# Move the second layer's inner normalisation of y from the Vector engine to the Scalar engine, with GpSimd preparing the per-token shift

A Trainium2 kernel in raw Bass, reviewed for correctness before it was run.

## The reference

~~~python
import numpy as np
import jax
import jax.numpy as jnp
def _softmax(x, axis=-1):
    return jax.nn.softmax(x, axis=axis)
def _gelu(x):
    return jax.nn.gelu(x, approximate=True)
def _silu(x):
    return jax.nn.silu(x)
def _sigmoid(x):
    return jax.nn.sigmoid(x)
def _layernorm(x, axis=-1, eps=1e-05):
    m = jnp.mean(x, axis=axis, keepdims=True)
    v = jnp.var(x, axis=axis, keepdims=True)
    return (x - m) / jnp.sqrt(v + eps)
def _scatter_add(tgt, idx, src, axis=0):
    return tgt.at[idx].add(src)
def _segment_sum(src, seg, n):
    return jax.ops.segment_sum(src, seg, n)
kernel_name = 'mk_cond_seq_d2_seqx_r4_335717'
def setup_inputs(seed: int=0):
    np.random.seed(seed)
    _w = jnp.asarray
    def _rec_inputs():
        import jax
        import jax.numpy as jnp
        _rk = jax.random.key(seed)
        x = 7.22e-05 + 1 * jax.random.normal(jax.random.fold_in(_rk, 1), (4, 512, 256), jnp.float32)
        _lenS = 512 - jax.random.randint(jax.random.fold_in(_rk, 7), (4,), 0, max(1, 512 // 4) + 1, jnp.int32)
        _lenS2 = 512 - jax.random.randint(jax.random.fold_in(_rk, 8), (4,), 0, max(1, 512 // 4) + 1, jnp.int32)
        cond_2048 = 0.00782532 + 1.00527 * jax.random.normal(jax.random.fold_in(_rk, 11), (4, 512), jnp.float32)
        _validS = jnp.arange(512)[None, :] < _lenS[:, None]
        _validS2 = jnp.arange(512)[None, :] < _lenS2[:, None]
        _causal = jnp.tril(jnp.ones((512, 512), dtype=bool))
        mask_BxSx1_fk1 = jnp.where(jnp.ones((4, 512, 1), dtype=bool), 1.0, 0.0).astype(jnp.float32)
        mask_BxS_ff1 = jnp.where(jnp.ones((4, 512), dtype=bool), 1.0, 0.0).astype(jnp.float32)
        return (x, cond_2048, mask_BxSx1_fk1, mask_BxS_ff1)
    x, cond_2048, mask_BxSx1_fk1, mask_BxS_ff1 = _rec_inputs()
    def _L0_cond_setup():
        import jax, jax.numpy as jnp
        import numpy as np
        B, T, D, H, TE = (4, 512, 256, 8, 512)
        EPS = 1e-05
        def _ln(x, w, b):
            m = jnp.mean(x, axis=-1, keepdims=True)
            v = jnp.mean((x - m) ** 2, axis=-1, keepdims=True)
            return (x - m) * jax.lax.rsqrt(v + EPS) * w + b
        key = jax.random.key(seed)
        ks = jax.random.split(key, 16)
        s = 0.02
        inp = {'x': jax.random.normal(ks[0], (B, T, D), jnp.float32), 'emb': jax.random.normal(ks[1], (B, TE), jnp.float32), 'src_mask': (jax.random.uniform(ks[2], (B, T, 1)) > 0.2).astype(jnp.float32), 'num_head': H, 'ln_w': jnp.ones((D,), jnp.float32), 'ln_b': jnp.zeros((D,), jnp.float32), 'Wq': jax.random.normal(ks[3], (D, D), jnp.float32) * s, 'bq': jnp.zeros((D,), jnp.float32), 'Wk': jax.random.normal(ks[4], (D, D), jnp.float32) * s, 'bk': jnp.zeros((D,), jnp.float32), 'Wv': jax.random.normal(ks[5], (D, D), jnp.float32) * s, 'bv': jnp.zeros((D,), jnp.float32), 'W_emb': jax.random.normal(ks[6], (TE, 2 * D), jnp.float32) * s, 'b_emb': jnp.zeros((2 * D,), jnp.float32), 'ln2_w': jnp.ones((D,), jnp.float32), 'ln2_b': jnp.zeros((D,), jnp.float32), 'W_out': jax.random.normal(ks[7], (D, D), jnp.float32) * s, 'b_out': jnp.zeros((D,), jnp.float32)}
        return inp
    _L0_cond_all = _L0_cond_setup()
    _L0_cond_in = {k: v for k, v in _L0_cond_all.items() if k in ('ln_w', 'ln_b', 'Wq', 'bq', 'Wk', 'bk', 'Wv', 'bv', 'W_emb', 'b_emb', 'ln2_w', 'ln2_b', 'W_out', 'b_out')}
    del _L0_cond_all
    def _L1_cond_setup():
        import jax, jax.numpy as jnp
        import numpy as np
        B, T, D, H, TE = (8, 256, 256, 16, 512)
        LN_EPS = 1e-05
        def layer_norm(x, w, b):
            m = jnp.mean(x, axis=-1, keepdims=True)
            v = jnp.var(x, axis=-1, keepdims=True)
            return (x - m) / jnp.sqrt(v + LN_EPS) * w + b
        key = jax.random.key(seed)
        ks = jax.random.split(key, 8)
        s = lambda k, sh: jax.random.normal(k, sh, jnp.float32) * 0.02
        return dict(x=jax.random.normal(ks[0], (B, T, D), jnp.float32), emb=jax.random.normal(ks[1], (B, TE), jnp.float32), src_mask=jnp.ones((B, T), jnp.float32), norm_w=jnp.ones((D,), jnp.float32), norm_b=jnp.zeros((D,), jnp.float32), q_w=s(ks[2], (D, D)), q_b=jnp.zeros((D,), jnp.float32), k_w=s(ks[3], (D, D)), k_b=jnp.zeros((D,), jnp.float32), v_w=s(ks[4], (D, D)), v_b=jnp.zeros((D,), jnp.float32), emb_w=s(ks[5], (TE, 2 * D)), emb_b=jnp.zeros((2 * D,), jnp.float32), sb_norm_w=jnp.ones((D,), jnp.float32), sb_norm_b=jnp.zeros((D,), jnp.float32), out_w=s(ks[6], (D, D)), out_b=jnp.zeros((D,), jnp.float32))
    _L1_cond_all = _L1_cond_setup()
    _L1_cond_in = {k: v for k, v in _L1_cond_all.items() if k in ('norm_w', 'norm_b', 'q_w', 'q_b', 'k_w', 'k_b', 'v_w', 'v_b', 'emb_w', 'emb_b', 'sb_norm_w', 'sb_norm_b', 'out_w', 'out_b')}
    del _L1_cond_all
    return {'x': x, 'cond_2048': cond_2048, 'mask_BxSx1_fk1': mask_BxSx1_fk1, 'mask_BxS_ff1': mask_BxS_ff1, 'L0_cond_ln_w': _L0_cond_in['ln_w'], 'L0_cond_ln_b': _L0_cond_in['ln_b'], 'L0_cond_Wq': _L0_cond_in['Wq'], 'L0_cond_bq': _L0_cond_in['bq'], 'L0_cond_Wk': _L0_cond_in['Wk'], 'L0_cond_bk': _L0_cond_in['bk'], 'L0_cond_Wv': _L0_cond_in['Wv'], 'L0_cond_bv': _L0_cond_in['bv'], 'L0_cond_W_emb': _L0_cond_in['W_emb'], 'L0_cond_b_emb': _L0_cond_in['b_emb'], 'L0_cond_ln2_w': _L0_cond_in['ln2_w'], 'L0_cond_ln2_b': _L0_cond_in['ln2_b'], 'L0_cond_W_out': _L0_cond_in['W_out'], 'L0_cond_b_out': _L0_cond_in['b_out'], 'L1_cond_norm_w': _L1_cond_in['norm_w'], 'L1_cond_norm_b': _L1_cond_in['norm_b'], 'L1_cond_q_w': _L1_cond_in['q_w'], 'L1_cond_q_b': _L1_cond_in['q_b'], 'L1_cond_k_w': _L1_cond_in['k_w'], 'L1_cond_k_b': _L1_cond_in['k_b'], 'L1_cond_v_w': _L1_cond_in['v_w'], 'L1_cond_v_b': _L1_cond_in['v_b'], 'L1_cond_emb_w': _L1_cond_in['emb_w'], 'L1_cond_emb_b': _L1_cond_in['emb_b'], 'L1_cond_sb_norm_w': _L1_cond_in['sb_norm_w'], 'L1_cond_sb_norm_b': _L1_cond_in['sb_norm_b'], 'L1_cond_out_w': _L1_cond_in['out_w'], 'L1_cond_out_b': _L1_cond_in['out_b']}
def reference(x, cond_2048, mask_BxSx1_fk1, mask_BxS_ff1, L0_cond_ln_w, L0_cond_ln_b, L0_cond_Wq, L0_cond_bq, L0_cond_Wk, L0_cond_bk, L0_cond_Wv, L0_cond_bv, L0_cond_W_emb, L0_cond_b_emb, L0_cond_ln2_w, L0_cond_ln2_b, L0_cond_W_out, L0_cond_b_out, L1_cond_norm_w, L1_cond_norm_b, L1_cond_q_w, L1_cond_q_b, L1_cond_k_w, L1_cond_k_b, L1_cond_v_w, L1_cond_v_b, L1_cond_emb_w, L1_cond_emb_b, L1_cond_sb_norm_w, L1_cond_sb_norm_b, L1_cond_out_w, L1_cond_out_b):
    import jax
    import jax.numpy as jnp
    def _L0_cond_ref(x, emb, src_mask, num_head, ln_w, ln_b, Wq, bq, Wk, bk, Wv, bv, W_emb, b_emb, ln2_w, ln2_b, W_out, b_out):
        import jax, jax.numpy as jnp
        import numpy as np
        B, T, D, H, TE = (4, 512, 256, 8, 512)
        EPS = 1e-05
        def _ln(x, w, b):
            m = jnp.mean(x, axis=-1, keepdims=True)
            v = jnp.mean((x - m) ** 2, axis=-1, keepdims=True)
            return (x - m) * jax.lax.rsqrt(v + EPS) * w + b
        b, t, d = x.shape
        h = num_head
        dh = d // h
        xn = _ln(x, ln_w, ln_b)
        q = xn @ Wq + bq
        k = xn @ Wk + bk + (1.0 - src_mask) * -1000000.0
        q = jax.nn.softmax(q.reshape(b, t, h, dh), axis=-1)
        k = jax.nn.softmax(k.reshape(b, t, h, dh), axis=1)
        v = ((xn @ Wv + bv) * src_mask).reshape(b, t, h, dh)
        att = jnp.einsum('bnhd,bnhl->bhdl', k, v)
        y = jnp.einsum('bnhd,bhdl->bnhl', q, att).reshape(b, t, d)
        emb_out = (jax.nn.silu(emb) @ W_emb + b_emb)[:, None, :]
        scale, shift = jnp.split(emb_out, 2, axis=2)
        hh = _ln(y, ln2_w, ln2_b) * (1.0 + scale) + shift
        hh = jax.nn.silu(hh) @ W_out + b_out
        return x + hh
    def _L1_cond_ref(x, emb, src_mask, norm_w, norm_b, q_w, q_b, k_w, k_b, v_w, v_b, emb_w, emb_b, sb_norm_w, sb_norm_b, out_w, out_b):
        import jax, jax.numpy as jnp
        import numpy as np
        B, T, D, H, TE = (8, 256, 256, 16, 512)
        LN_EPS = 1e-05
        def layer_norm(x, w, b):
            m = jnp.mean(x, axis=-1, keepdims=True)
            v = jnp.var(x, axis=-1, keepdims=True)
            return (x - m) / jnp.sqrt(v + LN_EPS) * w + b
        Bx, Tx, Dx = x.shape
        xn = layer_norm(x, norm_w, norm_b)
        q = (xn @ q_w + q_b).reshape(Bx, Tx, H, -1)
        k = (xn @ k_w + k_b).reshape(Bx, Tx, H, -1)
        att = jnp.einsum('bnhl,bmhl->bnmh', q, k)
        mask = src_mask.reshape(Bx, 1, Tx, 1)
        att = att + (1.0 - mask) * -1000000.0
        att = jax.nn.softmax(att, axis=2)
        v = ((xn @ v_w + v_b) * src_mask[:, :, None]).reshape(Bx, Tx, H, -1)
        y = jnp.einsum('bnmh,bmhl->bnhl', att, v).reshape(Bx, Tx, Dx)
        e = jax.nn.silu(emb) @ emb_w + emb_b
        scale, shift = jnp.split(e[:, None, :], 2, axis=2)
        h = layer_norm(y, sb_norm_w, sb_norm_b) * (1.0 + scale) + shift
        h = jax.nn.silu(h) @ out_w + out_b
        return x + h
    x = _L0_cond_ref(x, cond_2048, mask_BxSx1_fk1, 8, L0_cond_ln_w, L0_cond_ln_b, L0_cond_Wq, L0_cond_bq, L0_cond_Wk, L0_cond_bk, L0_cond_Wv, L0_cond_bv, L0_cond_W_emb, L0_cond_b_emb, L0_cond_ln2_w, L0_cond_ln2_b, L0_cond_W_out, L0_cond_b_out)
    x = _L1_cond_ref(x, cond_2048, mask_BxS_ff1, L1_cond_norm_w, L1_cond_norm_b, L1_cond_q_w, L1_cond_q_b, L1_cond_k_w, L1_cond_k_b, L1_cond_v_w, L1_cond_v_b, L1_cond_emb_w, L1_cond_emb_b, L1_cond_sb_norm_w, L1_cond_sb_norm_b, L1_cond_out_w, L1_cond_out_b)
    return x
_drawn_inputs = setup_inputs
def setup_inputs(seed=0):
    import zlib
    import numpy as np
    out = dict(_drawn_inputs(seed))
    spreads = {'L0_cond_ln_w': (1.0, 0.6),
     'L0_cond_ln_b': (0.0, 0.1),
     'L0_cond_bq': (0.0, 0.8),
     'L0_cond_bk': (0.0, 0.8),
     'L0_cond_bv': (0.0, 0.1),
     'L0_cond_b_emb': (0.0, 0.1),
     'L0_cond_ln2_w': (1.0, 0.2),
     'L0_cond_ln2_b': (0.0, 0.44),
     'L0_cond_b_out': (0.0, 0.1),
     'L1_cond_norm_w': (1.0, 0.536),
     'L1_cond_norm_b': (0.0, 0.1),
     'L1_cond_q_b': (0.0, 0.8),
     'L1_cond_k_b': (0.0, 0.8),
     'L1_cond_v_b': (0.0, 0.1),
     'L1_cond_emb_b': (0.0, 0.275),
     'L1_cond_sb_norm_w': (1.0, 0.2),
     'L1_cond_sb_norm_b': (0.0, 0.415),
     'L1_cond_out_b': (0.0, 0.1)}
    factors = {'L0_cond_Wq': 8.0, 'L0_cond_Wk': 8.0, 'L1_cond_q_w': 3.001, 'L1_cond_k_w': 2.886}
    for name, (base, spread) in spreads.items():
        noise = np.random.default_rng([zlib.crc32(name.encode()), seed]).standard_normal(out[name].shape)
        drawn = base * np.exp(spread * noise) if base else spread * noise
        out[name] = jnp.asarray(drawn.astype(out[name].dtype))
    for name, factor in factors.items():
        out[name] = (out[name] * factor).astype(out[name].dtype)
    return out
~~~

## The kernel before

This version passed the check below.

Parts that the change does not touch are left out, as marked.

~~~python
from contextlib import ExitStack
import numpy as np
import concourse.bass as bass
from concourse import mybir
P = 128
B, T, D, TE = 4, 512, 256, 512
NT = T // P
KT = D // P
H0, DH0 = 8, 32
H1, DH1 = 16, 16
G, HG = 4, 4
EPS = 1e-5
MASKED = 1.0e6
N_COLS = 46
SPLIT = 6 * DH1
R_MASK = SPLIT
R_MAX = R_MASK + 3
K_MAX = R_MAX
K_EXP = R_MAX + 2
PROBS = 2
PLACES_Q = (slice(0, 3), slice(3, 5), slice(5, 6))
PLACES_K = (slice(1, 6, 2), slice(2, 5, 2), slice(0, 1))
F32 = mybir.dt.float32
BF16 = mybir.dt.bfloat16
ALU = mybir.AluOpType
ACT = mybir.ActivationFunctionType
AX = mybir.AxisListType
class Signal:
    def __init__(self, sem, per_batch):
        self.sem, self.per_batch = sem, per_batch
    def at(self, b, k):
        return b * self.per_batch + k
class Chain:
    def __init__(self, engine, steps, b):
# ... lines 35 to 39 left out
def build(nc, a, out):
    with ExitStack() as ctx:
        def sb(name, shape, dt=F32):
            return ctx.enter_context(nc.sbuf_tensor(name, shape, dt))
        def sem(name):
            return ctx.enter_context(nc.semaphore(name))
        def counted(name, per_batch):
            return Signal(sem(name), per_batch)
        consts = sb("consts", [P, 2 * P + B + 2])
        ident = consts[:, 0:P]
# ... lines 50 to 63 left out
        b_emb = cols[:, 16:24].rearrange("p (i o) -> p i o", o=4)
        bias_col_in = cols[:, 24:30].rearrange("p (i f) -> p i f", f=KT)
        cond = cols[:, 30:46].rearrange("p (c b) -> p c b", b=B)
        ln_b_wide = sb("ln_b_wide", [P, 2, KT, P])
        bias_col = sb("bias_col", [P, 3, KT])
        vec = sb("vec", [P, 5 * D])
        bias_qv0_in = vec[:, 0:2 * D]
        bias_v1_in = vec[:, 2 * D:3 * D]
        bias_out = vec[:, 3 * D:5 * D].rearrange("p (i d) -> p i d", i=2)
        bias_qv0 = sb("bias_qv0", [P, 2 * D])
        bias_v1 = sb("bias_v1", [P, D])
        cond_tanh = sb("cond_tanh", [P, TE // P, B])
        cond_t = sb("cond_t", [P, TE // P, 32])
        emb = sb("emb", [P, 2, 4, B])
        emb_s1 = sb("emb_s1", [P, 2, KT, B])
        emb_t = sb("emb_t", [P, 2, KT, B])
        by_batch = sb("by_batch", [P, 16, B])
        film = by_batch[:, 0:8, :].rearrange("p (i c f) b -> p i c f b", i=2, c=2)
        minus_half = sb("minus_half", [P, NT])
        eps_col = sb("eps_col", [P, NT])
        x = sb("x", [P, B, NT, D])
        xn = [sb("xn_in", [P, NT, D]), sb("xn_mid", [P, NT, D])]
        xn_t = [sb(f"xn_t{i}", [P, KT, T]) for i in range(2)]
        stats = [sb(f"stats{i}", [P, NT, 6]) for i in range(2)]
        mean_var = [sb(f"mean_var{i}", [P, NT, 2]) for i in range(2)]
        var_eps = [sb(f"var_eps{i}", [P, NT]) for i in range(2)]
        rstd = [sb(f"rstd{i}", [P, NT]) for i in range(2)]
        spare = sb("spare", [P, 8])
        film_now = sb("film_now", [P, 2 * KT])
        mask_now = sb("mask_now", [P, NT])
        half_h = sb("half_h", [P, KT, T])
        tanh_h = sb("tanh_h", [P, KT, T])
        y = sb("y", [P, NT, D])
        mask1_part = sb("mask1_part", [B, 3, T], BF16)
        qk = sb("qk", [P, KT, 2, T])
        qk_rest = sb("qk_rest", [P, KT, 2, T])
        qk_part = sb("qk_part", [P, 3, KT, 2, T], BF16)
        w_emb = [v.rearrange("p (c n) -> p c n", c=TE // P) for v in (
            qk[:, :, :, :].rearrange("p f s t -> p (f s t)"),
            qk_part[:, 0:2, :, :, :].rearrange("p a f s t -> p (a f s t)").bitcast(F32))]
        cond_part, bias_part = tanh_h, half_h[:, 0, 0:D]
        mask1_wide = qk_rest[0:B, :, :, :].rearrange("p f s t -> p (f s) t")
        mask1_rows, mask1_rest = mask1_wide[:, 0, :], mask1_wide[:, 1:4, :]
        q_stack = sb("q_stack", [P, H1, T], BF16)
        k_stack = sb("k_stack", [P, H1, T], BF16)
        v_sum = sb("v_sum", [P, NT, D])
        v1 = sb("v1", [P, NT, H1, 32])
        row_max = sb("row_max", [P, G, NT, HG])
        max_rest = sb("max_rest", [P, G, NT, HG])
        max_part = sb("max_part", [P, G, NT, 2, HG], BF16)
        max_row = sb("max_row", [2 * HG, G, T], BF16)
        o_sb = sb("o_sb", [P, 2, T])
        o_rec = sb("o_rec", [P, G, NT, HG])
        probs_room = probs[:, :, :, :].rearrange("p a b t -> p (a b t)")
        in_probs = lambda at, n: probs_room[:, at * T:(at + n) * T]
# ... lines 119 to 131 left out
        ps = ctx.enter_context(nc.psum_tensor("ps", [P, 8, 512], F32))
        scratch = nc.dram_tensor("scratch", (KT, 2, SPLIT, P // DH1, T), BF16, kind="Internal").ap()
        mask1_scratch = nc.dram_tensor("mask1_scratch", (B, 3, T), BF16, kind="Internal").ap()
        SCORES = 0
        MAXIMA = 3
        OUTPUT = 5
        TURNED = 6
        SIDE = 7
# ... lines 140 to 148 left out
        stats_ready = [counted(f"stats_ready{i}", 1) for i in range(4)]
        rstd_ready = [counted(f"rstd_ready{i}", 1) for i in range(4)]
        xn_ready = [counted(f"xn_ready{i}", NT) for i in range(4)]
        tp_ready = [counted(f"tp_ready{i}", KT) for i in range(4)]
        xnt_ready = [counted(f"xnt_ready{i}", KT) for i in range(2)]
# ... lines 154 to 180 left out
        part1_ready = counted("part1_ready", KT)
        part2_ready = counted("part2_ready", KT)
        part_kept = [counted(f"part_kept{f}", 6 * 16) for f in range(KT)]
        stack_loaded = [counted(f"stack_loaded{g}", 3 * 16) for g in range(G)]
        v_ps = counted("v_ps", 2)
        v_sum_ready = counted("v_sum_ready", 2)
        v1_ready = counted("v1_ready", NT)
        a_ps = counted("a_ps", G * HG * NT)
        a_read = counted("a_read", G * HG * NT)
        max_part_ready = counted("max_part_ready", G)
        max_row_ps = counted("max_row_ps", G)
        max_row_ready = counted("max_row_ready", G)
        max_loaded = [counted(f"max_loaded{g}", 2 * 16) for g in range(G)]
        s_ps = counted("s_ps", G * NT * HG)
        probs_ready = counted("probs_ready", G * NT * HG)
        probs_used = counted("probs_used", G * NT)
        o_copied = counted("o_copied", G)
        o_tp_ps = counted("o_tp_ps", G)
        y1_done = counted("y1_done", G)
        stored = counted("stored", 16)
        dve_a = counted("dve_a", 7)
        dve_b = counted("dve_b", 5)
        dve_pre = counted("dve_pre", 1)
        dve_att = counted("dve_att", 2 * G)
        norm_y = counted("norm_y", G)
        dve_post = counted("dve_post", 2)
        mask_now_ready = counted("mask_now_ready", 1)
        pool_norm = [counted(f"pool_norm{i}", 1) for i in range(4)]
        SETUP_POOL = 4
        STEPS = G * NT
        tail = {name: sem(f"tail_{name}") for name in ("sum", "stats", "var", "rstd", "xn", "tp", "half", "tanh", "silu", "out", "x")}
        half_of = lambda j: slice(j * T // 2, (j + 1) * T // 2)
        OUT_BANKS = (4, SIDE)
        XN_POST, OUT_AT = (5, 6), (9, 10)
        PRE_AT = {1: ("xn", 0), 2: ("xn", 1), 3: ("qk", 0), 4: ("qk", 1), 7: ("qk", 2), 8: ("qk", 3), 11: ("v", 0), 12: ("v", 1)}
        SECOND_PART = {6: 0, 10: 1}
        FIRST_PRE_AT = {1: ("qk", 2), 2: ("qk", 3), 3: ("v", 0), 4: ("v", 1)}
        FIRST_SECOND_PART = {4: 1}
        FIRST_MAXIMA = 4
        block = ctx.enter_context(nc.Block())
        rows = lambda v: v.rearrange("(c p) n -> p c n", p=P)
        tokens_of = lambda b: x[:, bass.ds(b, 1), :, :].rearrange("p a n d -> p (a n) d")
        def first(b):
            return isinstance(b, int) and b == 0
        TURN_AT, ATT_AT, Y_AT, NORM_AT, XN_AT, SILU_AT, LAST_AT = 0, 1, 2, 3, 4, 5, 6
        EARLY_BANK = 5
        def layer0(engine, stage_a, both):
            stage_a(0)
            with engine.Fori(0, B - 2) as b:
                both(b)
            both(B - 2, early=True)
        def maxima_at(pre, att_b, s):
            if att_b is None:
                if FIRST_MAXIMA <= s < FIRST_MAXIMA + HG + 2:
                    return (pre, *divmod(s - FIRST_MAXIMA, HG))
                return (None, 0, 0)
            g, m = divmod(s + 2 + NT, HG)
            if g < G:
                return (att_b, g, m)
            return (pre, g - G, m)
        def piece(pre, s):
            return (FIRST_PRE_AT if first(pre) else PRE_AT).get(s, (None, 0))
        def rows_turned_at(pre, att_b, s):
            if att_b is None:
                return (pre if s == FIRST_MAXIMA + HG else None, 0)
            if s % NT != 2:
                return (None, 0)
            return (att_b, s // NT + 1) if s // NT + 1 < G else (pre, 0)
        def layer1(engine, turn, last_b, last_post):
            turn(0, None, None, last_b)
# ... lines 251 to 256 left out
        def _(sp):
# ... lines 258 to 310 left out
            def turn(pre, att_b, post, beside=lambda s: None):
# ... lines 312 to 320 left out
                if pre is not None:
                    keep(pre, 0, 1)
                    keep(pre, 0, 2)
                    if att_b is None:
                        sp.wait_ge(s_mask_kept, 16)
                        sp.wait_ge(s_setup_pool, SETUP_POOL)
                    else:
                        sp.wait_ge(s_ps.sem, s_ps.at(att_b, NT * HG))
                    load_stack(pre, 0)
# ... lines 330 to 336 left out
                    keep(pre, 1, 1)
                    keep(pre, 1, 2)
                if post is not None:
                    sp.wait_ge(x_ready[1].sem, x_ready[1].at(post, 2))
                    sp.dma_start(out[post].rearrange("(n p) d -> p n d", p=P), tokens_of(post)).then_inc(stored.sem, 16)
                if pre is not None:
                    if att_b is not None:
                        sp.wait_ge(s_ps.sem, s_ps.at(att_b, 3 * NT * HG))
                    load_stack(pre, 2)
                    load_max(pre, 0)
            def last_post():
                for j in range(2):
                    sp.wait_ge(tail["x"], j + 1)
                    sp.dma_start(out[B - 1, j * T // 2:(j + 1) * T // 2].rearrange("(n p) d -> p n d", p=P),
                                 x[:, B - 1, 2 * j:2 * j + 2, :]).then_inc(s_last, 16)
            layer1(sp, turn, lambda s: None, last_post)
            sp.wait_ge(stored.sem, stored.at(B - 2, 16))
            sp.wait_ge(s_last, 2 * 16)
        @block.gpsimd
        def _(pool):
            k0 = [0]
            def link(instruction):
                k0[0] += 1
                instruction.then_inc(s_setup_pool, 1)
                pool.wait_ge(s_setup_pool, k0[0])
            link(nc.gpsimd.memset(minus_half[:, :], -0.5))
            link(nc.gpsimd.memset(eps_col[:, :], EPS))
            def clear():
                link(nc.gpsimd.memset(q_stack[SPLIT:P, :, :], 1.0))
                link(nc.gpsimd.memset(k_stack[SPLIT:P, :, :], 1.0))
                assert k0[0] == SETUP_POOL
                pool.wait_ge(loaded["masks"], 2 * 16)
                link(nc.gpsimd.tensor_scalar(mask1_rest[:, 0, :], mask1_rows, 1.0, MASKED, ALU.subtract, ALU.mult))
                link(nc.gpsimd.tensor_copy(mask1_part[:, 0, :], mask1_rest[:, 0, :]))
                link(nc.gpsimd.tensor_tensor(mask1_rest[:, 1, :], mask1_rest[:, 0, :], mask1_part[:, 0, :], ALU.subtract))
                link(nc.gpsimd.tensor_copy(mask1_part[:, 1, :], mask1_rest[:, 1, :]))
                link(nc.gpsimd.tensor_tensor(mask1_rest[:, 2, :], mask1_rest[:, 1, :], mask1_part[:, 1, :], ALU.subtract))
                nc.gpsimd.tensor_copy(mask1_part[:, 2, :], mask1_rest[:, 2, :]).then_inc(s_mask_parts, 1)
            def norm(i, b):
                m = i % 2
                pool.wait_ge(stats_ready[i].sem, stats_ready[i].at(b, 1))
                nc.gpsimd.tensor_tensor(var_eps[m][:, :], mean_var[m][:, :, 1], eps_col[:, :], ALU.add).then_inc(pool_norm[i].sem, 1)
                pool.wait_ge(pool_norm[i].sem, pool_norm[i].at(b, 1))
                nc.gpsimd.tensor_tensor(rstd[m][:, :], var_eps[m][:, :], minus_half[:, :], ALU.pow).then_inc(rstd_ready[i].sem, 1)
            def plus_bias(layer, b):
                pool.wait_ge(xn_ready[2 * layer].sem, xn_ready[2 * layer].at(b, NT))
                nc.gpsimd.tensor_tensor(spare[:, 4:5], eps_col[:, 0:1], eps_col[:, 0:1], ALU.add)
                nc.gpsimd.tensor_tensor(tokens_of(b), tokens_of(b), bias_out[:, layer:layer + 1, :].to_broadcast([P, NT, D]),
                                        ALU.add).then_inc(plus_ready[layer].sem, 1)
            def split(b, f):
                pool.wait_ge(part0_ready.sem, part0_ready.at(b, f + 1))
                nc.gpsimd.tensor_tensor(qk_rest[:, f, :, :], qk[:, f, :, :], qk_part[:, 0, f, :, :], ALU.subtract
                                        ).then_inc(rest_ready.sem, 1)
                pool.wait_ge(part1_ready.sem, part1_ready.at(b, f + 1))
                nc.gpsimd.tensor_tensor(qk_part[:, 2, f, :, :], qk_rest[:, f, :, :], qk_part[:, 1, f, :, :], ALU.subtract
                                        ).then_inc(part2_ready.sem, 1)
            def stage_a(b):
                norm(0, b)
                pool.wait_ge(loaded["vectors"], 16)
                plus_bias(0, b)
                pool.wait_ge(plus_ready[0].sem, plus_ready[0].at(b, 1))
                clear()
                pool.wait_ge(loaded["x_rest"], 16)
            def both(b, early=False):
                norm(0, b + 1)
                plus_bias(0, b + 1)
                if early:
                    norm(2, 0)
                norm(1, b)
                if early:
                    split(0, 0)
            layer0(pool, stage_a, both)
            def last_b(s):
                if s == Y_AT:
# ... lines 411 to 423 left out
            def last_post():
                for j in range(2):
                    two = slice(2 * j, 2 * j + 2)
                    pool.wait_ge(tail["stats"], j + 1)
                    nc.gpsimd.tensor_tensor(var_eps[1][:, two], mean_var[1][:, two, 1], eps_col[:, two], ALU.add).then_inc(tail["var"], 1)
                    pool.wait_ge(tail["var"], j + 1)
                    nc.gpsimd.tensor_tensor(rstd[1][:, two], var_eps[1][:, two], minus_half[:, two], ALU.pow).then_inc(tail["rstd"], 1)
                    pool.wait_ge(tail["rstd"], j + 1)
            layer1(pool, turn, last_b, last_post)
        @block.scalar
        def _(act):
            act.wait_ge(loaded["cols"], 16)
            nc.scalar.activation(cond_tanh[:, :, :], cond, ACT.Tanh, scale=0.5).then_inc(s_tanh_c, 1)
            def take_xn_t(layer, b, f, bank):
                act.wait_ge(tp_ready[2 * layer].sem, tp_ready[2 * layer].at(b, f + 1))
                nc.scalar.copy(xn_t[layer][:, f, :], ps[:, bank, :]).then_inc(xnt_ready[layer].sem, 1)
            def modulate(layer, b, f, bank):
                act.wait_ge(tp_ready[2 * layer + 1].sem, tp_ready[2 * layer + 1].at(b, f + 1))
                nc.scalar.activation(half_h[:, f, :], ps[:, bank, :], ACT.Identity, bias=film_now[:, KT + f:KT + f + 1],
                                     scale=film_now[:, f:f + 1]).then_inc(half_ready[layer].sem, 1)
            def tanh(layer, b):
                act.wait_ge(half_ready[layer].sem, half_ready[layer].at(b, KT))
                nc.scalar.activation(tanh_h[:, :, :], half_h[:, :, :], ACT.Tanh).then_inc(tanh_ready[layer].sem, 1)
            def take_qk(b, f, side, bank):
                act.wait_ge(qk_ps.sem, qk_ps.at(b, 2 * f + side + 1))
                nc.scalar.activation(qk[:, f, side, :], ps[:, bank, :], ACT.Identity, bias=bias_col[:, 1 + side, f:f + 1]
                                     ).then_inc(qk_ready.sem, 1)
            def first_part(b, f):
# ... lines 452 to 493 left out
            def both(b, early=False):
# ... lines 495 to 497 left out
                if early:
                    take_xn_t(1, 0, 0, EARLY_BANK)
                modulated(b, (4, 6) if early else (4, 5))
                if early:
                    take_xn_t(1, 0, 1, EARLY_BANK)
# ... lines 503 to 511 left out
            def last_b(s):
                if s == TURN_AT:
                    b_take(B - 1, 0, 2)
                if s == XN_AT:
                    modulated(B - 1, (0, 1))
            def exponential(b, s, hh):
                u = HG * s + hh
                act.wait_ge(s_ps.sem, s_ps.at(b, u + 1))
                if s >= PROBS:
                    act.wait_ge(probs_used.sem, probs_used.at(b, s - PROBS + 1))
                elif not first(b):
                    act.wait_ge(probs_used.sem, probs_used.at(b - 1, STEPS + s - PROBS + 1))
                nc.scalar.activation(probs[:, s % PROBS, hh, :], ps[:, SCORES + u % 3, :], ACT.Exp
                                     ).then_inc(probs_ready.sem, 1)
            def take_max_row(b, g):
# ... lines 527 to 531 left out
            def mask_v(b, n):
# ... lines 533 to 537 left out
                nc.scalar.activation(v1[:, n, :, 0:DH1], v_sum[:, n, :].rearrange("p (h l) -> p h l", l=DH1), ACT.Copy,
                                     scale=mask_now[:, n:n + 1]).then_inc(v1_ready.sem, 1)
            def take_o(b, g):
                act.wait_ge(probs_used.sem, probs_used.at(b, NT * (g + 1)))
                if g >= 2:
                    act.wait_ge(o_tp_ps.sem, o_tp_ps.at(b, g - 1))
                elif not first(b):
                    act.wait_ge(o_tp_ps.sem, o_tp_ps.at(b - 1, G + g - 1))
                nc.scalar.copy(o_sb[:, g % 2, :], ps[:, OUTPUT, :]).then_inc(o_copied.sem, 1)
            def read_side(pre, post, s):
                if post is not None and s in XN_POST:
                    modulate(1, post, XN_POST.index(s), SIDE)
                    if s == XN_POST[-1]:
                        tanh(1, post)
                if pre is not None:
                    what, k = piece(pre, s)
                    if what == "xn":
                        take_xn_t(1, pre, k, SIDE)
                    if what == "qk":
                        take_qk(pre, k // 2, k % 2, SIDE)
                        if k % 2 == 1:
                            first_part(pre, k // 2)
                    seconds = FIRST_SECOND_PART if first(pre) else SECOND_PART
                    if s in seconds:
                        second_part(pre, seconds[s])
            def turn(pre, att_b, post, beside=lambda s: None):
                for s in range(STEPS):
                    beside(s)
                    for hh in range(HG):
                        if att_b is not None:
                            exponential(att_b, s, hh)
                        if hh == 0:
                            read_side(pre, post, s - 1)
                        if hh == 2 and att_b is not None and s in (4, 8, 12):
                            take_o(att_b, s // NT - 1)
                        if hh == 2 and post is not None and s == 0:
                            take_o(post, G - 1)
                        row_b, row_g = rows_turned_at(pre, att_b, s)
                        if hh == 2 and row_b is not None:
                            take_max_row(row_b, row_g)
                        if hh == 2 and pre is not None and s >= STEPS - 2:
                            mask_v(pre, s - (STEPS - 2))
                        if hh == 3 and att_b is not None and s <= 1:
                            mask_v(att_b, 2 + s)
            def last_post():
                take_o(B - 1, G - 1)
                for j in range(2):
                    for f in range(KT):
                        act.wait_ge(tail["tp"], KT * j + f + 1)
                        nc.scalar.activation(half_h[:, f, half_of(j)], ps[:, KT * j + f, 0:T // 2], ACT.Identity,
                                             bias=film_now[:, KT + f:KT + f + 1], scale=film_now[:, f:f + 1]
                                             ).then_inc(tail["half"], 1)
                    act.wait_ge(tail["half"], KT * (j + 1))
                    nc.scalar.activation(tanh_h[:, :, half_of(j)], half_h[:, :, half_of(j)], ACT.Tanh).then_inc(tail["tanh"], 1)
            layer1(act, turn, last_b, last_post)
        @block.vector
        def _(dve):
            k0 = [0]
            def link(instruction):
                k0[0] += 1
                instruction.then_inc(s_setup_dve, 1)
                dve.wait_ge(s_setup_dve, k0[0])
            def weights0():
# ... lines 601 to 603 left out
                dve.wait_ge(s_tanh_c, 1)
                link(nc.vector.memset(cond_t[:, :, :], 0.0))
                now = cond_t[:, :, 0:B]
                link(nc.vector.scalar_tensor_tensor(now, cond_tanh[:, :, :], 1.0, cond, ALU.add, ALU.mult))
                nc.vector.tensor_scalar(now, now, 0.5, None, ALU.mult).then_inc(s_cond_t, 1)
            def gains(layer, weights):
                for f in range(KT):
                    for wt in weights:
                        last = nc.vector.tensor_scalar(wt[:, f, :], wt[:, f, :], ln_w[:, layer, f:f + 1], None, ALU.mult)
                return last
            def biases0():
                dve.wait_ge(s_bias0_ps, 1)
                gains(0, (w_k0, w_qv0)).then_inc(s_weights0, 1)
                nc.vector.tensor_tensor(bias_col[:, 0, :], ps[:, 4, 0:KT], bias_col_in[:, 0, :], ALU.add)
                dve.wait_ge(loaded["vectors"], 16)
                link(nc.vector.tensor_tensor(bias_qv0[:, :], ps[:, 5, :], bias_qv0_in, ALU.add))
            def rest_of_setup():
                dve.wait_ge(loaded["ident"], 16)
# ... lines 622 to 626 left out
                nc.vector.tensor_tensor(emb[:, :, :, :], ps[:, 4, 0:2 * 4 * B].rearrange("p (i o b) -> p i o b", i=2, o=4),
                                             b_emb[:, :, :].unsqueeze(3).to_broadcast([P, 2, 4, B]), ALU.add
                                        ).then_inc(s_bias1_read, 1)
                link(gains(1, (w_q1, w_k1, w_v1)))
                dve.wait_ge(s_bias1_read, 1)
                link(nc.vector.tensor_scalar(emb_s1[:, :, :, :], emb[:, :, 0:KT, :], 1.0, 0.5, ALU.add, ALU.mult))
                nc.vector.tensor_tensor(film[:, :, 0, :, :], emb_s1[:, :, :, :],
                                        ln2_w[:, :, :].unsqueeze(3).to_broadcast([P, 2, KT, B]), ALU.mult)
                link(nc.vector.tensor_tensor(emb_t[:, :, :, :], emb_s1[:, :, :, :],
                                             ln2_b[:, :, :].unsqueeze(3).to_broadcast([P, 2, KT, B]), ALU.mult))
                for i in range(2):
                    last = nc.vector.scalar_tensor_tensor(film[:, i, 1, :, :], emb[:, i, KT:2 * KT, :], 0.5,
                                                          emb_t[:, i, :, :], ALU.mult, ALU.add)
                last.then_inc(s_setup, 1)
                dve.wait_ge(s_setup, 1)
            def token_stats(i, src, n):
                return nc.vector.bn_stats(stats[i % 2][:, n, :], src[:, n, :])
            def mean_and_variance(i, b):
                m = i % 2
# ... lines 646 to 649 left out
            def norm_stats(i, b, src, step):
# ... lines 651 to 653 left out
                mean_and_variance(i, b)
            def norm_tile(i, b, src, n):
                m = i % 2
                if n == 0:
                    dve.wait_ge(stats_ready[i].sem, stats_ready[i].at(b, 1))
                    dve.wait_ge(rstd_ready[i].sem, rstd_ready[i].at(b, 1))
                nc.vector.tensor_scalar(xn[m][:, n, :], src[:, n, :], mean_var[m][:, n, 0:1], rstd[m][:, n:n + 1],
                                        ALU.subtract, ALU.mult).then_inc(xn_ready[i].sem, 1)
            def norm_apply(i, b, src):
                for n in range(NT):
                    norm_tile(i, b, src, n)
            def silu(layer, b, f):
                if f == 0:
                    dve.wait_ge(tanh_ready[layer].sem, tanh_ready[layer].at(b, 1))
                nc.vector.scalar_tensor_tensor(tanh_h[:, f, :], tanh_h[:, f, :], 1.0, half_h[:, f, :],
                                               ALU.add, ALU.mult).then_inc(silu_ready[layer].sem, 1)
            def residual(layer, b, j, bank):
                if j == 0:
# ... lines 672 to 799 left out
            def split_max(b, g):
                step = Chain(dve, dve_att, b)
                step.k = 2 * g
                dve.wait_ge(a_read.sem, a_read.at(b, (g + 1) * HG * NT))
                step(nc.vector.tensor_scalar(max_part[:, g, :, 0, :], row_max[:, g, :, :], -1.0, None, ALU.mult))
                step(nc.vector.tensor_tensor(max_rest[:, g, :, :], row_max[:, g, :, :], max_part[:, g, :, 0, :], ALU.add))
                nc.vector.tensor_scalar(max_part[:, g, :, 1, :], max_rest[:, g, :, :], -1.0, None, ALU.mult
                                        ).then_inc(max_part_ready.sem, 1)
            def normalise(b, g):
# ... lines 809 to 813 left out
                nc.vector.tensor_tensor(
                    y[:, :, g * HG * DH1:(g + 1) * HG * DH1].rearrange("p n (h l) -> p n h l", l=DH1),
                    o[:, :, :, 0:DH1], o_rec[:, g, :, :].unsqueeze(3).to_broadcast([P, NT, HG, DH1]), ALU.mult
                ).then_inc(y1_done.sem, 1)
            def take_v(b, j):
# ... lines 819 to 827 left out
                if pre is not None and piece(pre, s)[0] == "v":
                    take_v(pre, piece(pre, s)[1])
            def between(pre, att_b, post, s, n):
                if n == 0:
                    read_side(pre, post, s - 1)
                if pre is not None and not first(pre):
                    src = tokens_of(pre)
                    if s == 0:
                        last = token_stats(2, src, n)
                        if n == NT - 1:
                            Chain(dve, dve_pre, pre)(last)
                            mean_and_variance(2, pre)
                    if s == 1 and n >= 1:
                        for tile in ((), (0, 1), (2,), (3,))[n]:
                            norm_tile(2, pre, src, tile)
                if post is not None:
                    if s == 1 and n == 3:
                        normalise(post, G - 1)
                    if s == 3:
                        if n == 0:
                            dve.wait_ge(y1_done.sem, y1_done.at(post, G))
                        last = token_stats(3, y, n)
                        if n == NT - 1:
                            step = Chain(dve, dve_post, post)
                            step(last)
                            mean_and_variance(3, post)
                            step(this_batch(film_now[:, :], 2 * KT, 2 * KT, post))
                    if s == 4:
                        norm_tile(3, post, y, n)
                    if s == OUT_AT[0] - 1 and n in (1, 3):
                        silu(1, post, n // 2)
                if att_b is not None:
                    if s in (5, 9, 13) and n == 1:
                        normalise(att_b, s // NT - 1)
            def turn(pre, att_b, post, beside=lambda s: None):
                for s in range(STEPS):
                    beside(s)
                    b, g, m = maxima_at(pre, att_b, s)
                    for n in range(NT):
                        if b is not None:
                            maximum(b, g, m, n)
                        between(pre, att_b, post, s, n)
                    if b is not None and m == HG - 1:
                        split_max(b, g)
            def last_post():
                b = B - 1
                normalise(b, G - 1)
                dve.wait_ge(y1_done.sem, y1_done.at(b, G))
                this_batch(film_now[:, :], 2 * KT, 2 * KT, b)
                for j in range(2):
                    for n in (2 * j, 2 * j + 1):
                        last = token_stats(3, y, n)
                    last.then_inc(tail["sum"], 1)
                    dve.wait_ge(tail["sum"], j + 1)
                    for n in (2 * j, 2 * j + 1):
                        last = nc.vector.bn_aggr(mean_var[1][:, n, :], stats[1][:, n, :])
                    last.then_inc(tail["stats"], 1)
                for j in range(2):
                    dve.wait_ge(tail["stats"], j + 1)
                    dve.wait_ge(tail["rstd"], j + 1)
                    for n in (2 * j, 2 * j + 1):
                        nc.vector.tensor_scalar(xn[1][:, n, :], y[:, n, :], mean_var[1][:, n, 0:1], rstd[1][:, n:n + 1],
                                                ALU.subtract, ALU.mult).then_inc(tail["xn"], 1)
                for j in range(2):
                    dve.wait_ge(tail["tanh"], j + 1)
                    nc.vector.scalar_tensor_tensor(tanh_h[:, :, half_of(j)], tanh_h[:, :, half_of(j)], 1.0,
                                                   half_h[:, :, half_of(j)], ALU.add, ALU.mult).then_inc(tail["silu"], 1)
                dve.wait_ge(plus_ready[1].sem, plus_ready[1].at(b, 1))
                for j in range(2):
# ... lines 897 to 902 left out
        def _(pe):
            mm = nc.tensor.matmul
            def bias_column(to, wt, layer):
                for o in range(KT):
                    for f in range(KT):
                        last = mm(to[:, o:o + 1], wt[:, f, o * P:(o + 1) * P], ln_b[:, layer, f:f + 1],
                                  start=(f == 0), stop=(f == KT - 1))
                return last
            def bias_row(to, wt, layer):
                for f in range(KT):
                    last = mm(to, ln_b_wide[:, layer, f, :], wt[:, f, :], start=(f == 0), stop=(f == KT - 1))
                return last
            def rest_of_setup():
                pe.wait_ge(qv_read.sem, 1)
# ... lines 917 to 946 left out
            def turn_xn(i, b, f, bank):
                for n in range(NT):
                    if f == 0:
                        pe.wait_ge(xn_ready[i].sem, xn_ready[i].at(b, n + 1))
                    last = nc.tensor.transpose(ps[:, bank, n * P:(n + 1) * P], xn[i % 2][:, n, f * P:(f + 1) * P], ident)
                last.then_inc(tp_ready[i].sem, 1)
            def turn_half(i, b, f, bank, half):
                for n in (2 * half, 2 * half + 1):
                    if f == 0:
                        pe.wait_ge(xn_ready[i].sem, xn_ready[i].at(b, n + 1))
                    last = nc.tensor.transpose(ps[:, bank, n * P:(n + 1) * P], xn[i % 2][:, n, f * P:(f + 1) * P], ident)
                if half == 1:
# ... lines 959 to 1057 left out
            pe.wait_ge(s_setup, 1)
            pe.wait_ge(s_setup_pool, SETUP_POOL)
            def last_b(s):
                if s == TURN_AT:
# ... lines 1062 to 1081 left out
            def turn_max(b, g):
# ... lines 1083 to 1092 left out
                last.then_inc(max_row_ps.sem, 1)
            def scores(b, s, hh):
                g, m = divmod(s, NT)
                if m == 0 and hh == 0:
# ... lines 1097 to 1105 left out
            def weigh(b, s):
# ... lines 1107 to 1114 left out
                for hh in range(HG):
                    pe.wait_ge(probs_ready.sem, probs_ready.at(b, HG * s + hh + 1))
                    last = mm(ps[32 * hh:32 * hh + 32, OUTPUT, :], v1[:, m, g * HG + hh, :], probs[:, s % PROBS, hh, :],
                              start=(m == 0), stop=(m == NT - 1))
# ... lines 1119 to 1205 left out
            def last_post():
# ... lines 1207 to 1209 left out
                for j in range(2):
                    for f in range(KT):
                        for n in (2 * j, 2 * j + 1):
                            pe.wait_ge(tail["xn"], n + 1)
                            last = nc.tensor.transpose(ps[:, KT * j + f, (n % 2) * P:(n % 2 + 1) * P],
                                                       xn[1][:, n, f * P:(f + 1) * P], ident)
# ... lines 1216 to 1222 left out
_INS = ['x', 'mask_BxSx1_fk1', 'mask_BxS_ff1', 'L0_cond_Wq', 'L0_cond_Wk', 'L0_cond_Wv', 'L0_cond_W_emb', 'L0_cond_W_out',
        'L1_cond_q_w', 'L1_cond_k_w', 'L1_cond_v_w', 'L1_cond_emb_w', 'L1_cond_out_w']
def kernel(**inputs):
# ... lines 1226 to 1247 left out
    aps = {name: nc.dram_tensor(f"in_{name}", v.shape, mybir.dt.from_np(v.dtype), kind="ExternalInput").ap()
           for name, v in arrays.items()}
    out = nc.dram_tensor("out_0", (B, T, D), F32, kind="ExternalOutput").ap()
# ... lines 1251 to 1254 left out
~~~

## The change

In the pipelined turns of layer 1, the layer norm of the attention output `y` was applied tile by tile on the Vector engine, which also computes the row maxima. The change has GpSimd extend `norm(3, b)` by two small products that give `shift = -mean * rstd`. The Scalar engine then applies `Identity(rstd * y + shift)` to one token tile per head slot of step 4 and signals `xn_ready[3]` itself. The Vector engine loses four tile operations per turn, and the batch handled by `last_post` keeps the old path.

~~~diff
--- before.py
+++ after.py
@@ -87,8 +87,11 @@
         stats = [sb(f"stats{i}", [P, NT, 6]) for i in range(2)]
         mean_var = [sb(f"mean_var{i}", [P, NT, 2]) for i in range(2)]
         var_eps = [sb(f"var_eps{i}", [P, NT]) for i in range(2)]
         rstd = [sb(f"rstd{i}", [P, NT]) for i in range(2)]
+        mean_rstd = sb("mean_rstd", [P, NT])
+        shift = sb("shift", [P, NT])
+        minus_one = sb("minus_one", [P, NT])
         spare = sb("spare", [P, 8])
         film_now = sb("film_now", [P, 2 * KT])
         mask_now = sb("mask_now", [P, NT])
         half_h = sb("half_h", [P, KT, T])
@@ -204,10 +207,10 @@
         dve_att = counted("dve_att", 2 * G)
         norm_y = counted("norm_y", G)
         dve_post = counted("dve_post", 2)
         mask_now_ready = counted("mask_now_ready", 1)
-        pool_norm = [counted(f"pool_norm{i}", 1) for i in range(4)]
-        SETUP_POOL = 4
+        pool_norm = [counted(f"pool_norm{i}", 3 if i == 3 else 1) for i in range(4)]
+        SETUP_POOL = 5
         STEPS = G * NT
         tail = {name: sem(f"tail_{name}") for name in ("sum", "stats", "var", "rstd", "xn", "tp", "half", "tanh", "silu", "out", "x")}
         half_of = lambda j: slice(j * T // 2, (j + 1) * T // 2)
         OUT_BANKS = (4, SIDE)
@@ -360,8 +363,9 @@
                 instruction.then_inc(s_setup_pool, 1)
                 pool.wait_ge(s_setup_pool, k0[0])
             link(nc.gpsimd.memset(minus_half[:, :], -0.5))
             link(nc.gpsimd.memset(eps_col[:, :], EPS))
+            link(nc.gpsimd.memset(minus_one[:, :], -1.0))
             def clear():
                 link(nc.gpsimd.memset(q_stack[SPLIT:P, :, :], 1.0))
                 link(nc.gpsimd.memset(k_stack[SPLIT:P, :, :], 1.0))
                 assert k0[0] == SETUP_POOL
@@ -376,9 +380,17 @@
                 m = i % 2
                 pool.wait_ge(stats_ready[i].sem, stats_ready[i].at(b, 1))
                 nc.gpsimd.tensor_tensor(var_eps[m][:, :], mean_var[m][:, :, 1], eps_col[:, :], ALU.add).then_inc(pool_norm[i].sem, 1)
                 pool.wait_ge(pool_norm[i].sem, pool_norm[i].at(b, 1))
-                nc.gpsimd.tensor_tensor(rstd[m][:, :], var_eps[m][:, :], minus_half[:, :], ALU.pow).then_inc(rstd_ready[i].sem, 1)
+                root = nc.gpsimd.tensor_tensor(rstd[m][:, :], var_eps[m][:, :], minus_half[:, :], ALU.pow)
+                if i < 3:
+                    root.then_inc(rstd_ready[i].sem, 1)
+                    return
+                root.then_inc(pool_norm[i].sem, 1)
+                pool.wait_ge(pool_norm[i].sem, pool_norm[i].at(b, 2))
+                nc.gpsimd.tensor_tensor(mean_rstd[:, :], mean_var[m][:, :, 0], rstd[m][:, :], ALU.mult).then_inc(pool_norm[i].sem, 1)
+                pool.wait_ge(pool_norm[i].sem, pool_norm[i].at(b, 3))
+                nc.gpsimd.tensor_tensor(shift[:, :], mean_rstd[:, :], minus_one[:, :], ALU.mult).then_inc(rstd_ready[i].sem, 1)
             def plus_bias(layer, b):
                 pool.wait_ge(xn_ready[2 * layer].sem, xn_ready[2 * layer].at(b, NT))
                 nc.gpsimd.tensor_tensor(spare[:, 4:5], eps_col[:, 0:1], eps_col[:, 0:1], ALU.add)
                 nc.gpsimd.tensor_tensor(tokens_of(b), tokens_of(b), bias_out[:, layer:layer + 1, :].to_broadcast([P, NT, D]),
@@ -567,8 +579,13 @@
                         if att_b is not None:
                             exponential(att_b, s, hh)
                         if hh == 0:
                             read_side(pre, post, s - 1)
+                        if post is not None and s == 4:
+                            if hh == 0:
+                                act.wait_ge(rstd_ready[3].sem, rstd_ready[3].at(post, 1))
+                            nc.scalar.activation(xn[1][:, hh, :], y[:, hh, :], ACT.Identity, bias=shift[:, hh:hh + 1],
+                                                 scale=rstd[1][:, hh:hh + 1]).then_inc(xn_ready[3].sem, 1)
                         if hh == 2 and att_b is not None and s in (4, 8, 12):
                             take_o(att_b, s // NT - 1)
                         if hh == 2 and post is not None and s == 0:
                             take_o(post, G - 1)
@@ -851,10 +868,8 @@
                             step = Chain(dve, dve_post, post)
                             step(last)
                             mean_and_variance(3, post)
                             step(this_batch(film_now[:, :], 2 * KT, 2 * KT, post))
-                    if s == 4:
-                        norm_tile(3, post, y, n)
                     if s == OUT_AT[0] - 1 and n in (1, 3):
                         silu(1, post, n // 2)
                 if att_b is not None:
                     if s in (5, 9, 13) and n == 1:
~~~

## The check

The check is the build for the chip, then a run in the instruction-level simulator with its race detector on. The run must end, and the outputs must be finite and agree with the reference within bounds. The ways it can end:

A. it passes
B. a data race: two accesses to the same memory (SBUF, PSUM or DRAM) that nothing orders, a PSUM bank conflict among them
C. a semaphore race: a wait that different increments can meet, or an increment or clear that is not ordered with a wait and can change what the wait sees
D. deadlock or hang: instructions wait on each other for ever, whether the build finds the cycle, the simulator stops, or the run times out
E. NaN or inf turns up in an output or on the way
F. wrong values: finite, but they differ from the reference by more than the check allows
G. a read of memory that was never written or still holds another tile's data, or an access out of bounds
H. the build refuses the kernel: no space, an operand or instruction that the hardware rules do not allow, or a check of the builder such as low-precision accumulation
I. the chip stops the program with an error

## The review, before the run

**`y`, overwritten inside the same turn.** This is the highest risk. ACT now reads `y[:, hh, :]` at s == 4 for hh 0..3. DVE writes columns 0:64 of all four tiles of `y` in `normalise(att_b, 0)`, under `if s in (5, 9, 13) and n == 1`. Before the change both accesses were on DVE. Now a semaphore path must keep the reads first.

The visible path starts at `take_o(att_b, 0)`, which bumps `o_copied`. PE then turns o and bumps `o_tp_ps`, and `normalise` presumably waits on that. `take_o` runs at s == 4, hh == 2. The new activation stands above it in the loop body, so tiles 0, 1 and 2 are issued first and are covered. Tile 3 is issued at hh == 3, after `o_copied` has been signalled.

Other edges that could cover tile 3:
- Scores use three banks (`SCORES + u % 3`), so PE's score u needs exponential u-3. Tile 3 follows exponential 19. Only exponential 20, needed by score 23 at (5, 3), proves it finished.
- `maximum(5, 0)` and `maximum(5, 1)` pair with PE at (5, 0) and (5, 1), whose scores prove exponentials only up to 18.
- PE's `turn_half(3, post, 0, SIDE, half)`, begun at s == 5, waits for `xn_ready[3]` tile by tile. It helps if PE issues it before turning o. That bank is released by ACT's `read_side` at (5, 0), so a late slot in PE's step is natural. The DVE slot n == 1 suggests the turn of o comes early.

The PE loop is not shown, so this is not proved. As far as the visible code goes, the read of `y[:, 3, 0:64]` and the DVE write are unordered. The added lines contain no wait that protects `y`.

**`film_now`.** DVE writes it after `mean_and_variance(3, post)` has signalled `stats_ready[3]`, and the removed `norm_tile` used to carry that write to ACT. It is still covered. `step(this_batch(...))` makes DVE wait, `maximum(4, 0)` then bumps `a_read`, PE needs that for its later maxima of step 4, and `turn_half` and `modulate` follow.

**`mean_var[1]`, `rstd[1]`, `shift`, `mean_rstd` on reuse.** DVE no longer waits for `rstd_ready[3]`. `silu(1, post)` waits for `tanh_ready[1]`, which follows `half_ready`, `tp_ready[3]`, PE's wait on `xn_ready[3]`, and ACT's wait on `rstd_ready[3]`. The next turn's `mean_and_variance` and pool `norm` come after that. Safe.

**`xn[1]`.** ACT's next write follows its own `tp_ready[3]` waits for both f. The DVE writes in `last_post` follow `silu`. Safe.

**First read of `y` by ACT.** `rstd_ready[3]` follows `stats_ready[3]`, which follows DVE's wait on `y1_done.at(post, G)`. Safe.

**Counts.** `pool_norm[3]` gets three increments per batch against waits 3b+1, 3b+2 and 3b+3. `rstd_ready[3]` gets one, from the `shift` product. `xn_ready[3]` gets four, all from ACT; `last_post` uses `tail["xn"]`. There are five setup links before the assert, matching `SETUP_POOL = 5`.

**Deadlock.** ACT's wait at (4, 0) needs DVE's step 3, hence PE's maxima of step 3 and scores up to 15. Those need exponential 12. Even with scores one step ahead, score 19 needs exponential 16, which is issued before the wait. `read_side(pre, post, 3)` also precedes it. The old DVE wait at step 4 makes it likely that pool runs `norm(3)` before `split`.

**Operands and space.** Scale and bias are `[P, 1]` slices, as in `modulate`. GpSimd touches only SBUF. The three new tensors take 16 bytes per partition each.

**Numerics.** The result is rstd·y − mean·rstd in fp32, the same function with different rounding. `Identity` is already used here.

Least trusted place: the activation at hh == 3 of step 4 against `normalise(att_b, 0)` at step 5.

A 0.27, B 0.63, C 0.01, D 0.03, E 0.01, F 0.03, G 0.01, H 0.01, I 0.00
Forecast: B

## The result

The version failed with a data race.

~~~text
RaceCondition: Single-core race (core 0)
WRITE(y) without proper synchronization with prior op READ(y) which is Activation instruction #194, but this WRITE is only synchronized with Activation instructions through #192.
Prior Instruction I-1070 : ACT Activation out=[dt.float32@xn_mid_set+768:[[1024, 128], [1, 256]]] in=[dt.float32@y_set+768:[[1024, 128], [1, 256]], dt.float32@shift_set+3:[[4, 128], [1, 1]], dt.float32@rstd1_set+3:[[4, 128], [1, 1]], 0] func=ActivationFunctionType.Identity  update:S[xn_ready3]++1
Current Instruction I-2498 : DVE TensorTensor wait:S[norm_y]>=R[DVE_tmp_2493] out=[dt.float32@y_set:[[1024, 128], [256, 4], [1, 64]]] in=[dt.float32@ps_set+3072:[[4096, 128], [32, 16], [1, 16]], dt.float32@o_rec_set:[[64, 128], [1, 16], [0, 16]]] op=AluOpType.mult  update:S[y1_done]++1
~~~

## The repair

A later version passed the same check. Against the failing version:

~~~diff
--- before.py
+++ after.py
@@ -866,18 +866,20 @@
                         last = token_stats(3, y, n)
                         if n == NT - 1:
                             step = Chain(dve, dve_post, post)
                             step(last)
                             mean_and_variance(3, post)
                             step(this_batch(film_now[:, :], 2 * KT, 2 * KT, post))
                     if s == OUT_AT[0] - 1 and n in (1, 3):
                         silu(1, post, n // 2)
                 if att_b is not None:
+                    if s == 5 and n == 1 and post is not None:
+                        dve.wait_ge(xn_ready[3].sem, xn_ready[3].at(post, NT))
                     if s in (5, 9, 13) and n == 1:
                         normalise(att_b, s // NT - 1)
             def turn(pre, att_b, post, beside=lambda s: None):
                 for s in range(STEPS):
                     beside(s)
                     b, g, m = maxima_at(pre, att_b, s)
                     for n in range(NT):
                         if b is not None:
                             maximum(b, g, m, n)
~~~

## Why

The change moves the read of `y` at step 4 from DVE to ACT, but the later write of `y` stays on DVE, and no semaphore orders that write after the last read.

**The two accesses.** The added line `nc.scalar.activation(xn[1][:, hh, :], y[:, hh, :], ACT.Identity, bias=shift[:, hh:hh + 1],` runs at `s == 4`, one token tile per `hh`. The tool's prior instruction reads `y_set+768` with bias `shift_set+3`. A row of `y` holds NT * D = 1024 elements and 768 = 3 * 256, so this is the tile at hh = 3.

The current instruction writes `y_set` from offset 0, as 4 tiles of 64 columns, from `ps_set+3072`. 3072 / 512 = 6, which is bank `TURNED`. Offset 0 in both `y` and `o_rec` means g = 0, so it is `normalise(att_b, 0)`, which DVE issues under `if s in (5, 9, 13) and n == 1` at s = 5. It overwrites columns 0:64 of every tile, tile 3 included.

**What order there is.** In ACT's loop at s = 4 the last activations come in this order:

1. Tile 2 at hh = 2.
2. The copy in `take_o(att_b, 0)`, also at hh = 2.
3. `exponential` at hh = 3.
4. Tile 3 at hh = 3.

No other activation falls between items 2 and 4. `take_max_row` needs s % NT == 2 when `att_b` is set, and the `mask_v` calls need s <= 1 or s >= 14. If the numbers count these activations one by one, then counting back from #194 for tile 3, the exponential is #193 and the `o_sb` copy is #192.

That fits "only synchronized with Activation instructions through #192". The write most likely depends on `o_copied`, through PE's turn and `o_tp_ps`. That chain proves that tiles 0 to 2 were read, and says nothing about tile 3, two instructions later.

Before the change, `norm_tile(3, post, y, n)` at step 4 and `normalise` at step 5 were both issued by DVE in that order. Moving one of them to ACT lost the order, because the wait on `norm_y` that stands before the write covers only DVE's own earlier instructions.

**The repair.** `dve.wait_ge(xn_ready[3].sem, xn_ready[3].at(post, NT))` goes in front of `normalise` at s = 5, n = 1. The value is 4 * post + 4. Only ACT's four activations per batch increment this semaphore, and ACT runs them in order, so the wait passes only after tile 3 has completed.

That is a real cure, because the write now waits for the completion of the very reads it would overwrite. The `normalise` calls at s = 9 and 13 follow on DVE and need no wait of their own. `post is not None` matches the condition under which ACT reads `y` in a turn. The repair holds no other lines.

**Not settled.** The lines of PE's turn and most of `normalise` are left out, so the middle of the `o_copied` chain is inferred. `turn_half` also waits for `xn_ready`. The message shows only that this wait did not order the write. The message does not name the trip of the batch loop. The message also does not say whether ACT would in fact have read overwritten bytes; it reports a missing order.

## On a chip

Potentially yes: the Trainium skill's "Trainium Architecture — The Big Picture" says the engines run independently and that unsynchronised access to the same memory is a real hazard. By the code, if ACT were late enough, it would normalise columns 0:64 of tile 3 from the next batch's `y`, giving finite wrong values that nothing in the printed kernel would report. Whether the timing on a chip would ever lose this race is not shown.

## The review in hindsight

The review was right, in letter and place. The step that decided it was listing who writes `y` next and following the visible path back: "Tile 3 is issued at hh == 3, after `o_copied` has been signalled." It separated tiles 0 to 2, which the `take_o` copy covers, from tile 3, which it does not. The tool's #192 and #194 show the same split.

It then tried the other edges that might have covered tile 3: the three score banks, the maxima, and PE's wait in `turn_half`. It left the last one open because the PE loop is not printed, and said so. The run settled that point: the wait gave no order before the write.

Its findings of no fault elsewhere agree with the later version, which changed only the order around `y` and passed. No real flaw stands out.

## What to carry to other kernels

When an operation moves from one engine to another, list every later write to the buffers it reads, because what kept the read first on the old engine may be gone. A chain through some other instruction of the new engine covers only what stands before that instruction in its stream, so count the position of the last read, not the first. Check whether the overwrite waits on the readers' own completion semaphore at its full count, as it does in the repair, and whether any other increment could meet that count.
